# A change to a kernel

A Trainium2 kernel in Tile. Each change is traced through the code before it is run; then its result is given, and at the end why.

## The inputs

From the reference program:

~~~python
kernel_name = 'mk_conv_preact_d2_conv_nchw512_8a238e'
~~~

The reference program's inputs, by name, type and shape:

~~~text
x: float32 [8, 512, 32, 32]
L0_conv_cv1_w: float32 [512, 512, 1, 1]
L0_conv_cv1_bn: float32 [4, 512]
L0_conv_cv2_w: float32 [512, 1024, 1, 1]
L0_conv_cv2_bn: float32 [4, 512]
L0_conv_m_cv1_w: float32 [2, 256, 256, 3, 3]
L0_conv_m_cv1_bn: float32 [2, 4, 256]
L0_conv_m_qkv_w: float32 [2, 768, 256, 1, 1]
L0_conv_m_rw: float32 [2, 1, 4, 64, 1, 32]
L0_conv_m_rh: float32 [2, 1, 4, 64, 32, 1]
L0_conv_m_cv2_w: float32 [2, 256, 256, 1, 1]
L0_conv_m_cv2_bn: float32 [2, 4, 256]
L1_conv_conv: float32 [512, 512, 1, 1]
L1_conv_S: float32 [512, 16]
L1_conv_T: float32 [512, 16]
~~~

## The kernel

This version passes the check below. Lines that stand in the diff are not repeated here, as marked.

~~~python
from contextlib import ExitStack
import concourse.bass as bass
import concourse.tile as tile
from concourse import mybir
from concourse.bass import ts
from concourse.masks import make_identity
from concourse._compat import with_exitstack
F32 = mybir.dt.float32
AF = mybir.ActivationFunctionType
ALU = mybir.AluOpType
AX = mybir.AxisListType
PSUM = bass.MemoryType.PSUM
P = 128
NB = 8
CT = 4
IT = 2
F = 32
HW = F * F
HALF = 512
# ... lines 20 to 83 stand in the diff
    nc.gpsimd.memset(ones, 1.0)
    mhalf = const.tile([P, BN_ALL], F32, name="mhalf")
    nc.gpsimd.memset(mhalf, -0.5)
    gmat = const.tile([P, P], F32, name="gmat")
    nc.gpsimd.memset(gmat, 1.0 / 16.0)
# ... lines 89 to 118 stand in the diff
            nc.vector.tensor_copy(self.gm, ps[:, :CT])
            self.d = small.tile([P, CT], F32, tag="gd", name=f"gd_{self.name}")
            nc.vector.tensor_tensor(self.d, self.mv[:, :, 0], self.gm, ALU.subtract)
            nc.vector.tensor_tensor(self.d, self.d, self.d, ALU.mult)
            nc.vector.tensor_tensor(self.d, self.d, self.mv[:, :, 1], ALU.add)
        def var(self):
            ps = bank(f"gv_{self.name}")
            nc.tensor.matmul(ps[:, :CT], gmat, self.d, start=True, stop=True)
            v = small.tile([P, CT], F32, tag="gv", name=f"gvs_{self.name}")
            nc.vector.tensor_scalar_add(v, ps[:, :CT], 1e-5)
# ... lines 129 to 322 stand in the diff
        nc.vector.tensor_copy(gi, gi_i)
        full = [P, 2 * CT, NG]
        sc = s_sb.rearrange("p a k g -> p (a k) g")
        cols = small.tile([P, 4, 2 * CT], F32, tag="cols", bufs=1, name="cols")
        top, rsum, gain, idx = (cols[:, j] for j in range(4))
        def wide(v):
            return v.unsqueeze(2).to_broadcast(full)
        e, oh, lower = scr[:, 1], scr[:, 2], scr[:, 3]
        nc.vector.tensor_reduce(top, sc, AX.X, ALU.max)
        nc.vector.tensor_tensor(e, sc, wide(top), ALU.subtract)
        nc.scalar.activation(e, e, AF.Exp)
        nc.vector.tensor_reduce(rsum, e, AX.X, ALU.add)
        nc.vector.reciprocal(rsum, rsum)
        nc.vector.tensor_tensor(e, e, wide(rsum), ALU.mult)
        nc.vector.tensor_reduce(gain, e, AX.X, ALU.max)
        nc.vector.tensor_tensor(oh, e, wide(gain), ALU.is_equal)
        nc.vector.tensor_tensor(oh, oh, gi, ALU.mult)
# ... lines 340 to 346 stand in the diff
                nc.tensor.transpose(ps[:NG, ts(k, P)], oh[:, CT * a + k], ident)
            nc.vector.tensor_copy(oht[:, a], ps[:NG])
# ... lines 349 to 355 stand in the diff
        )
        rank = small.tile([P, CT], F32, tag="rank", bufs=1, name="rank")
        for k in range(CT):
            ps = bank(f"rank_{k}")
            terms = [(ones, lower[:, CT + c]) for c in range(CT)] + [(ones, oh[:, CT + c]) for c in range(k)]
            terms.append((tri, oh[:, CT + k]))
            for n, (w, rhs) in enumerate(terms):
# ... lines 363 to 422 stand in the diff
    from concourse.bass_utils import run_bass_kernel_spmd
    a = {k: np.asarray(v) for k, v in inputs.items()}
    def tiled(w):
        w = w.reshape(*w.shape[:-2], -1, P, w.shape[-1])
# ... lines 427 to 440 stand in the diff
        "rw": a["L0_conv_m_rw"].reshape(NBLK, IT, P, F).transpose(2, 0, 1, 3),
        "rh": a["L0_conv_m_rh"].reshape(NBLK, IT, P, F).transpose(2, 0, 1, 3),
        "conv": tiled(a["L1_conv_conv"][:, :, 0, 0]),
        "s": tiled(a["L1_conv_S"]),
        "t": tiled(a["L1_conv_T"]),
    }
    nc = bacc.Bacc("TRN2", target_bir_lowering=False, num_devices=1)
    given, args = {}, []
    for name, v in arrays.items():
# ... lines 450 to 457 stand in the diff
~~~

## The check

Each version is built for the chip and then run in the instruction-level simulator with its race detector on. The run must end, and the outputs must be finite and agree with the reference within bounds. A version can fail by a data race, a semaphore race, a deadlock, NaN or inf, wrong values, a read of memory that it has not written, or a refusal by the build. The simulator fills memory that was never written with NaN and refuses most reads of bytes that still belong to an earlier tile. Tile gives a tile its slot at its first write; tiles of one tag take their slots in the order in which the code first writes them, while other ready work may be reordered; a deadlock over slots is found when the kernel is built. The race detector takes semaphore waits and drains, with what follows from them, as order. Queue order serves between TensorE's matmuls and transposes, except in the row-tile case below; on another engine it does not order a compute instruction's write after an earlier compute instruction's read, whatever the distance. It also counts as data races, when nothing orders them, two engines on one PSUM bank and 32-partition quadrant, reads included; two matmuls from different row tiles of one tiling mode into one bank and quadrant; and two Pool instructions in which different Q7 cores both read or both write the same 16 partitions, the cores being counted from each operand's start partition. A wait on an engine's compute instruction covers its earlier compute instructions. Most reads of SBUF or PSUM bytes last written under another tensor's name are refused, padding included.

## Change 1, to the kernel above

~~~diff
--- before.py
+++ after.py
@@ -20,64 +20,54 @@
 NBLK = 2
 HD = 64
 NG = 16
-QB = 256
-KP = 4
+KT = 8
+NGR = 17
 BN_CV1, BN_CV2, BN_M1, BN_M2, BN_ALL = 0, 4, 8, 12, 16
 @with_exitstack
 def conv_preact_kernel(ctx: ExitStack, tc: tile.TileContext, x, cv1, cv2, mcv1, qkv, mcv2, bn, rw, rh, conv, s_in, t_in, out):
     nc = tc.nc
-    const = ctx.enter_context(tc.tile_pool(name="const", bufs=1))
-    big = ctx.enter_context(tc.tile_pool(name="big", bufs=6))
-    mid = ctx.enter_context(tc.tile_pool(name="mid", bufs=2))
-    stp = ctx.enter_context(tc.tile_pool(name="stp", bufs=9))
-    wst = ctx.enter_context(tc.tile_pool(name="wst", bufs=2))
-    xpool = ctx.enter_context(tc.tile_pool(name="xpool", bufs=8))
-    small = ctx.enter_context(tc.tile_pool(name="small", bufs=2))
-    ps_a = ctx.enter_context(tc.tile_pool(name="ps_a", bufs=2, space=PSUM))
-    ps_t = ctx.enter_context(tc.tile_pool(name="ps_t", bufs=2, space=PSUM))
-    ps_o = ctx.enter_context(tc.tile_pool(name="ps_o", bufs=2, space=PSUM))
-    def big_tile(name, shape=(P, 2, HW)):
-        return big.tile(list(shape), F32, tag="big", name=name)
-    def mid_tile(name, shape=(P, HW)):
-        return mid.tile(list(shape), F32, tag="mid", name=name)
-    def acc_tile(name):
-        return ps_a.tile([P, 2, HALF], F32, tag="acc", name=name)
+    stt = nc.vector.scalar_tensor_tensor
+    def pool(name, bufs, **kw):
+        return ctx.enter_context(tc.tile_pool(name=name, bufs=bufs, **kw))
+    const = pool("const", 1)
+    dram = pool("dram", 1, space=bass.MemoryType.DRAM)
+    small = pool("small", 2)
+    qkvp = pool("qkvp", 2)
+    stp = pool("stp", 9)
+    one = pool("one", 1)
+    wp = pool("wp", 4)
+    gx = pool("gx", 4)
+    gy = pool("gy", 4)
+    gr = pool("gr", 2)
+    tp = pool("tp", 3)
+    wt = pool("wt", 3)
+    ps_l = pool("ps_l", 1, space=PSUM)
+    ps_m = pool("ps_m", 1, space=PSUM)
+    ps_o = pool("ps_o", 1, space=PSUM)
+    ps_f = pool("ps_f", 3, space=PSUM)
+    def pair(p, tag, name):
+        return p.tile([P, 2, HALF], F32, tag=tag, name=name)
     def bank(name):
-        return ps_t.tile([P, HALF], F32, tag="bank", name=name)
-    def whole(ps):
-        return ps.rearrange("p h n -> p (h n)")
-    def rows(ap):
-        return ap.rearrange("p (r c) -> p r c", c=F)
-    def load_x(n):
-        tiles = []
-        for k in range(CT):
-            t = xpool.tile([P, HW], F32, tag="x", name=f"x_{n}_{k}")
-            nc.sync.dma_start(out=t, in_=x[n, ts(k, P), :])
-            tiles.append(t)
-        return tiles
-    xs = load_x(0)
+        return ps_f.tile([P, HALF], F32, tag="bank", name=name)
+    def half_tile(name):
+        return tp.tile([P, HALF], F32, tag="t", name=name)
+    def flat(t):
+        return t.rearrange("p a b -> p (a b)")
+    def load(dst, src):
+        nc.sync.dma_start(out=dst, in_=src)
+    def weights(name, shape, src):
+        t = wp.tile([P, *shape], F32, tag="w", name=name)
+        load(t, src)
+        return t
     bn_sb = const.tile([P, 4, BN_ALL], F32, name="bn_sb")
-    nc.scalar.dma_start(out=bn_sb, in_=bn)
-    w_cv1 = const.tile([P, CT, 512], F32, name="w_cv1")
-    nc.scalar.dma_start(out=w_cv1, in_=cv1)
     s_sb = const.tile([P, 2, CT, NG], F32, name="s_sb")
-    nc.scalar.dma_start(out=s_sb[:, 0], in_=s_in)
-    nc.scalar.dma_start(out=s_sb[:, 1], in_=t_in)
-    w_qkv = [const.tile([P, IT, 768], F32, name=f"w_qkv_{i}") for i in range(NBLK)]
-    w_m2 = [const.tile([P, IT, 256], F32, name=f"w_m2_{i}") for i in range(NBLK)]
     rw_sb = const.tile([P, NBLK, IT, F], F32, name="rw_sb")
     rh_sb = const.tile([P, NBLK, IT, F], F32, name="rh_sb")
-    def load_weights():
-        nc.scalar.dma_start(out=w_qkv[0], in_=qkv[0])
-        nc.scalar.dma_start(out=rw_sb, in_=rw)
-        nc.scalar.dma_start(out=rh_sb, in_=rh)
-        nc.scalar.dma_start(out=w_m2[0], in_=mcv2[0])
-        nc.sync.dma_start(out=w_qkv[1], in_=qkv[1])
-        nc.sync.dma_start(out=w_m2[1], in_=mcv2[1])
-    def stream(name, source, shape):
-        t = wst.tile([P, *shape], F32, tag="wst", name=name)
-        nc.sync.dma_start(out=t, in_=source)
-        return t
+    w_m1 = [[dram.tile([P, IT, IT, 3, P], F32, name=f"w_m1_{i}_{r}") for r in range(6)] for i in range(NBLK)]
+    w_l1 = [dram.tile([P, CT, 256], F32, name=f"w_l1_{c}") for c in range(2)]
+    r_dram = [dram.tile([P, IT, HW], F32, name=f"r_{i}") for i in range(NBLK)]
+    y_dram = [[dram.tile([P, IT, HW], F32, name=f"y_{n}_{j}") for j in range(4)] for n in range(NB)]
+    x2_dram = [dram.tile([P, 2, CT, HALF], F32, name=f"x2_{n}") for n in range(NB)]
     ident = const.tile([P, P], F32, name="ident")
     make_identity(nc, ident)
     ones = const.tile([P, P], F32, name="ones")
@@ -89,30 +79,28 @@
     g3 = gmat.rearrange("p (g e) -> p g e", e=16)
     nc.gpsimd.affine_select(out=g3, in_=g3, pattern=[[-16, 8], [0, 16]], compare_op=ALU.is_ge, fill=0.0, base=0, channel_multiplier=1)
     nc.gpsimd.affine_select(out=g3, in_=g3, pattern=[[16, 8], [0, 16]], compare_op=ALU.is_ge, fill=0.0, base=15, channel_multiplier=-1)
-    ypad = [const.tile([P, IT, F + 2, F + 2], F32, name=f"ypad{i}") for i in range(NBLK)]
-    for t in ypad:
-        nc.vector.memset(t, 0.0)
-    def inside(i, k):
-        return ypad[i][:, k, 1 : F + 1, 1 : F + 1]
+    ybuf = const.tile([P, IT, F + 4, F], F32, name="ybuf")
+    nc.vector.memset(ybuf, 0.0)
+    planes = [const.tile([P, NGR, F + 2], F32, name=f"plane{j}") for j in range(4)]
+    for t in planes:
+        nc.gpsimd.memset(t, 0.0)
+    plane_count = [0]
+    def y_rows(c, h):
+        return ybuf[:, c, 1 + 16 * h : 17 + 16 * h].rearrange("p r x -> p (r x)")
     bn_s = const.tile([P, BN_ALL], F32, name="bn_s")
     bn_b = const.tile([P, BN_ALL], F32, name="bn_b")
-    nc.vector.tensor_scalar_add(bn_b, bn_sb[:, 3], 1e-3)
-    nc.gpsimd.tensor_tensor(bn_s, bn_b, mhalf, ALU.pow)
-    nc.vector.tensor_tensor(bn_s, bn_s, bn_sb[:, 0], ALU.mult)
-    nc.vector.tensor_tensor(bn_b, bn_sb[:, 2], bn_s, ALU.mult)
-    nc.vector.tensor_tensor(bn_b, bn_sb[:, 1], bn_b, ALU.subtract)
     def bn_silu(dst, src, col):
         nc.scalar.activation(dst, src, AF.Silu, bias=bn_b[:, col : col + 1], scale=bn_s[:, col : col + 1])
     class GroupNorm:
-        def __init__(self, name, tiles):
-            self.name, self.tiles = name, tiles
-            self.mv = small.tile([P, CT, 2], F32, tag="mv", name=f"mv_{name}")
-        def stats(self, k):
-            st = small.tile([P, 2, 6], F32, tag="st", name=f"st_{self.name}_{k}")
-            for h in range(2):
-                nc.vector.bn_stats(st[:, h], self.tiles[k][:, ts(h, HALF)])
-            nc.vector.bn_aggr(self.mv[:, k], st.rearrange("p h s -> p (h s)"))
+        def __init__(self, name):
+            self.name = name
+            self.st = small.tile([P, CT, 2, 6], F32, tag="st", bufs=3, name=f"st_{name}")
+        def stats(self, k, h, src):
+            nc.vector.bn_stats(self.st[:, k, h], src)
         def mean(self):
+            self.mv = small.tile([P, CT, 2], F32, tag="mv", name=f"mv_{self.name}")
+            for k in range(CT):
+                nc.vector.bn_aggr(self.mv[:, k], self.st[:, k].rearrange("p h s -> p (h s)"))
             ps = bank(f"gm_{self.name}")
             nc.tensor.matmul(ps[:, :CT], gmat, self.mv[:, :, 0], start=True, stop=True)
             self.gm = small.tile([P, CT], F32, tag="gm", name=f"gms_{self.name}")
@@ -129,194 +117,319 @@
             self.rstd = small.tile([P, CT], F32, tag="gr", name=f"gr_{self.name}")
             nc.gpsimd.tensor_tensor(self.rstd, v, mhalf[:, :CT], ALU.pow)
             self.off = small.tile([P, CT], F32, tag="go", name=f"go_{self.name}")
-            nc.vector.scalar_tensor_tensor(self.off, self.gm, -1.0, self.rstd, ALU.mult, ALU.mult)
-        def apply(self):
-            xn = [big_tile(f"xn_{self.name}_{j}") for j in range(2)]
-            for k in range(CT):
-                nc.vector.tensor_scalar(
-                    xn[k // 2][:, k % 2], self.tiles[k], self.rstd[:, k : k + 1], self.off[:, k : k + 1], ALU.mult, ALU.add
+            stt(self.off, self.gm, -1.0, self.rstd, ALU.mult, ALU.mult)
+        def apply(self, k, dst, src):
+            nc.vector.tensor_scalar(dst, src, self.rstd[:, k : k + 1], self.off[:, k : k + 1], ALU.mult, ALU.add)
+    def accumulate(ps, terms):
+        for n, (w, moving) in enumerate(terms):
+            nc.tensor.matmul(ps, w, moving, start=(n == 0), stop=(n == len(terms) - 1))
+            if n % 2 and n < len(terms) - 1:
+                yield 1.72
+        yield 1.72 if len(terms) % 2 == 0 else 0.86
+    class Image:
+        def __init__(self, n):
+            self.n = n
+        def load_x(self):
+            n = self.n
+            self.gn0 = GroupNorm(f"a{n}")
+            self.xs = {}
+            for h in range(2):
+                for kp in range(2):
+                    t = pair(gx, "gx", f"x_{n}_{h}_{kp}")
+                    load(t, x[n, kp, :, :, ts(h, HALF)])
+                    for k in range(2):
+                        self.gn0.stats(2 * kp + k, h, t[:, k])
+                    self.xs[h, kp] = t
+        def norm_x(self):
+            self.gn0.mean()
+            self.gn0.var()
+            for (h, kp), t in self.xs.items():
+                for k in range(2):
+                    self.gn0.apply(2 * kp + k, t[:, k], t[:, k])
+        def conv1(self, cp):
+            n = self.n
+            w = weights(f"w_cv1_{n}_{cp}", (CT, 256), cv1[cp])
+            for h in range(2):
+                for co in range(IT):
+                    ps = bank(f"cv1_{n}_{cp}_{co}_{h}")
+                    yield from accumulate(ps, [(w[:, k, ts(co, P)], self.xs[h, k // 2][:, k % 2]) for k in range(CT)])
+                    dst = half_tile(f"y0_{n}_{co}_{h}") if cp == 0 else y_rows(co, h)
+                    bn_silu(dst, ps, BN_CV1 + IT * cp + co)
+                    load(y_dram[n][cp][:, co, ts(h, HALF)], dst)
+        def conv3(self, i):
+            n = self.n
+            name = f"{n}_{i}"
+            groups = ybuf.rearrange("p c r x -> p (c r x)").rearrange("p (g r x) -> p g r x", r=4, x=F)
+            d = [groups[:, 0:NGR, r] for r in range(4)] + [groups[:, 1 : NGR + 1, r] for r in range(2)]
+            def temp(nm):
+                return wt.tile([P, NGR, F], F32, tag="wt", name=f"{nm}_{name}")
+            def plane():
+                plane_count[0] += 1
+                return planes[plane_count[0] % 4]
+            def inner(u):
+                return u[:, :, 1 : F + 1]
+            def product(r, u):
+                w = weights(f"w_m1_{name}_{r}", (IT, IT, 3, P), w_m1[i][r])
+                ps = bank(f"m1_{name}_{r}")
+                terms = [(c, dx) for c in range(IT) for dx in range(3)]
+                for co in range(IT):
+                    for j, (c, dx) in enumerate(terms):
+                        nc.tensor.matmul(
+                            ps[:, ts(co, 256)].rearrange("p (t x) -> p t x", x=F),
+                            w[:, co, c, dx],
+                            u[:, 9 * c : 9 * c + 8, dx : dx + F],
+                            start=(j == 0),
+                            stop=(j == len(terms) - 1),
+                        )
+                        if j % 3 == 2 and (co, j) != (1, 5):
+                            yield 1.33
+                yield 1.33
+                self.ps = ps
+            z = self.z = qkvp.tile([P, IT, HW], F32, tag="z", bufs=1, name=f"z_{name}")
+            y4 = z.rearrange("p c (t j x) -> p (c t) j x", j=4, x=F)
+            y = [y4[:, :, j] for j in range(4)]
+            def tx(ap):
+                return ap.rearrange("p (g x) -> p g x", x=F)
+            mm, ss, dd = (pair(gx, "gx", f"{q}_{name}") for q in ("mm", "ss", "dd"))
+            a, b = temp("a"), temp("b")
+            stt(a, d[2], -4.0, d[4], ALU.mult, ALU.add)
+            stt(b, d[1], -4.0, d[3], ALU.mult, ALU.add)
+            u1, u2 = plane(), plane()
+            nc.vector.tensor_tensor(inner(u1), a, b, ALU.add)
+            nc.vector.tensor_tensor(inner(u2), a, b, ALU.subtract)
+            a, b = temp("a2"), temp("b2")
+            nc.vector.tensor_tensor(a, d[4], d[2], ALU.subtract)
+            nc.vector.tensor_tensor(b, d[3], d[1], ALU.subtract)
+            u3, u4 = plane(), plane()
+            stt(inner(u3), b, 2.0, a, ALU.mult, ALU.add)
+            stt(inner(u4), b, -2.0, a, ALU.mult, ALU.add)
+            yield from product(1, u1)
+            nc.scalar.copy(mm[:, 0], self.ps)
+            yield from product(2, u2)
+            u0, u5 = plane(), plane()
+            nc.gpsimd.tensor_tensor(inner(u0), d[0], d[2], ALU.subtract)
+            nc.gpsimd.tensor_tensor(inner(u5), d[5], d[3], ALU.subtract)
+            stt(inner(u0), inner(u0), 4.0, a, ALU.mult, ALU.add)
+            stt(inner(u5), b, -4.0, inner(u5), ALU.mult, ALU.add)
+            nc.vector.tensor_tensor(ss[:, 0], mm[:, 0], self.ps, ALU.add)
+            nc.vector.tensor_tensor(dd[:, 0], mm[:, 0], self.ps, ALU.subtract)
+            yield from product(3, u3)
+            nc.scalar.copy(mm[:, 1], self.ps)
+            yield from product(4, u4)
+            nc.vector.tensor_tensor(ss[:, 1], mm[:, 1], self.ps, ALU.add)
+            nc.vector.tensor_tensor(dd[:, 1], mm[:, 1], self.ps, ALU.subtract)
+            stt(y[1], tx(dd[:, 1]), 2.0, tx(dd[:, 0]), ALU.mult, ALU.add)
+            stt(y[2], tx(ss[:, 1]), 4.0, tx(ss[:, 0]), ALU.mult, ALU.add)
+            nc.vector.tensor_tensor(ss[:, 0], ss[:, 0], ss[:, 1], ALU.add)
+            stt(dd[:, 0], dd[:, 1], 8.0, dd[:, 0], ALU.mult, ALU.add)
+            yield from product(0, u0)
+            nc.vector.tensor_tensor(y[0], tx(self.ps), tx(ss[:, 0]), ALU.add)
+            yield from product(5, u5)
+            nc.vector.tensor_tensor(y[3], tx(self.ps), tx(dd[:, 0]), ALU.add)
+            for co in range(IT):
+                bn_silu(z[:, co], z[:, co], BN_M1 + IT * i + co)
+        def project(self, i):
+            name = f"{self.n}_{i}"
+            z = self.z
+            self.q = qkvp.tile([P, IT, HW], F32, tag="q", name=f"q_{name}")
+            self.k = qkvp.tile([P, IT, HW], F32, tag="k", name=f"k_{name}")
+            self.v = qkvp.tile([P, KT, 256], F32, tag="v", name=f"v_{name}")
+            load(self.k, r_dram[i])
+            w = weights(f"w_qkv_{name}", (IT, 768), qkv[i])
+            for hp in range(IT):
+                for sel in (1, 0):
+                    for h in range(2):
+                        ps = bank(f"qk_{name}_{hp}_{sel}_{h}")
+                        yield from accumulate(
+                            ps, [(w[:, c, ts(IT * sel + hp, P)], z[:, c, ts(h, HALF)]) for c in range(IT)]
+                        )
+                        if sel == 0:
+                            nc.scalar.mul(self.q[:, hp, ts(h, HALF)], ps, HD**-0.5)
+                        else:
+                            dst = self.k[:, hp, ts(h, HALF)]
+                            nc.vector.tensor_tensor(dst, ps, dst, ALU.add)
+                if hp == 0:
+                    for j2 in range(KT // 2):
+                        ps = bank(f"v_{name}_{j2}")
+                        for j in range(2):
+                            for c in range(IT):
+                                nc.tensor.matmul(
+                                    ps[:, ts(j, 256)],
+                                    z[:, c, ts(2 * j2 + j, P)],
+                                    w[:, c, 512:768],
+                                    start=(c == 0),
+                                    stop=(c == IT - 1),
+                                )
+                        yield 1.77
+                        nc.scalar.copy(flat(self.v[:, 2 * j2 : 2 * j2 + 2]), ps)
+        def conv_m2(self, i):
+            n = self.n
+            name = f"{n}_{i}"
+            w = weights(f"w_m2_{name}", (IT, 256), mcv2[i])
+            q = self.q
+            for h in range(2):
+                res = pair(gr, "gr", f"res_{name}_{h}")
+                load(res, y_dram[n][1 + i][:, :, ts(h, HALF)])
+                for co in range(IT):
+                    ps = bank(f"m2_{name}_{co}_{h}")
+                    yield from accumulate(ps, [(w[:, c, ts(co, P)], q[:, c, ts(h, HALF)]) for c in range(IT)])
+                    t = half_tile(f"m2s_{name}_{co}_{h}")
+                    bn_silu(t, ps, BN_M2 + IT * i + co)
+                    dst = y_rows(co, h) if i == 0 else res[:, co]
+                    nc.vector.tensor_tensor(dst, res[:, co], t, ALU.add)
+                    load(y_dram[n][2 + i][:, co, ts(h, HALF)], dst)
+        def conv2(self, h):
+            n = self.n
+            if h == 0:
+                self.gn1 = GroupNorm(f"b{n}")
+            ys = []
+            for j in range(4):
+                t = pair(gy, "gy", f"y_{n}_{h}_{j}")
+                load(t, y_dram[n][j][:, :, ts(h, HALF)])
+                ys.append(t)
+            for cp in range(2):
+                res = pair(gr, "gr", f"xr_{n}_{h}_{cp}")
+                load(res, x[n, cp, :, :, ts(h, HALF)])
+                for c in range(2):
+                    co = 2 * cp + c
+                    w = weights(f"w_cv2_{n}_{h}_{co}", (2 * CT, P), cv2[co])
+                    ps = bank(f"cv2_{n}_{h}_{co}")
+                    yield from accumulate(ps, [(w[:, k], ys[k // 2][:, k % 2]) for k in range(2 * CT)])
+                    t = half_tile(f"cv2s_{n}_{h}_{co}")
+                    bn_silu(t, ps, BN_CV2 + co)
+                    nc.vector.tensor_tensor(res[:, c], res[:, c], t, ALU.add)
+                    self.gn1.stats(co, h, res[:, c])
+                load(x2_dram[n][:, h, 2 * cp : 2 * cp + 2], res)
+        def norm_x2(self):
+            self.gn1.mean()
+            self.gn1.var()
+        def last(self, h):
+            n = self.n
+            x2, xn = [], []
+            for kp in range(2):
+                t = pair(gy, "gy", f"x2_{n}_{h}_{kp}")
+                load(t, x2_dram[n][:, h, 2 * kp : 2 * kp + 2])
+                u = pair(gy, "gy", f"xn_{n}_{h}_{kp}")
+                for k in range(2):
+                    self.gn1.apply(2 * kp + k, u[:, k], t[:, k])
+                x2.append(t)
+                xn.append(u)
+            for cp in range(2):
+                w = weights(f"w_l1_{n}_{h}_{cp}", (CT, 256), w_l1[cp])
+                for c in range(2):
+                    ps = bank(f"l1_{n}_{h}_{2 * cp + c}")
+                    yield from accumulate(ps, [(w[:, k, ts(c, P)], xn[k // 2][:, k % 2]) for k in range(CT)])
+                    nc.vector.tensor_tensor(x2[cp][:, c], ps, x2[cp][:, c], ALU.add)
+                load(out[n, cp, :, :, ts(h, HALF)], x2[cp])
+    class Unit:
+        def __init__(self, im, i, hp, half):
+            self.name = f"{im.n}_{i}_{hp}_{half}"
+            self.im, self.hp, self.half = im, hp, half
+            self.st, self.mx = [], None
+        def begin(self):
+            self.q, self.k, self.v = self.im.q, self.im.k, self.im.v
+        def logits(self, t):
+            if t == 0:
+                self.begin()
+            lg = pair(ps_l, "lg", f"lg_{self.name}_{t}")
+            for h in range(2):
+                r = slice(HD * h, HD * h + HD)
+                nc.tensor.matmul(
+                    lg[:, h], self.k[r, self.hp, ts(t, P)], self.q[r, self.hp, ts(self.half, HALF)], start=True, stop=True
                 )
-            return xn
-    def accumulate(ps, terms):
-        for n, (w, rhs) in enumerate(terms):
-            for h in range(2):
-                moving = rhs(h)
-                dst = ps[:, h]
-                if len(moving.shape) == 3:
-                    dst = rows(dst)
-                nc.tensor.matmul(dst, w, moving, start=(n == 0), stop=(n == len(terms) - 1))
-    def flat(t):
-        return lambda h: t[:, ts(h, HALF)]
-    def window(i, k, dy, dx):
-        return lambda h: ypad[i][:, k, 16 * h + dy : 16 * h + dy + 16, dx : dx + F]
-    def conv1(n, xn, after=()):
-        y0 = big_tile(f"y0_{n}")
-        for co in range(CT):
-            ps = acc_tile(f"cv1_{n}_{co}")
-            accumulate(ps, [(w_cv1[:, k, ts(co, P)], flat(xn[k // 2][:, k % 2])) for k in range(CT)])
-            if co < IT:
-                bn_silu(y0[:, co], whole(ps), BN_CV1 + co)
-            else:
-                bn_silu(inside(0, co - IT), rows(whole(ps)), BN_CV1 + co)
-            if co < len(after):
-                after[co]()
-        return y0
-    class Unit:
-        def __init__(self, name, q, k, vt, hp, iq):
-            self.name = f"{name}_{hp}_{iq}"
-            self.q, self.k, self.vt, self.hp, self.iq = q, k, vt, hp, iq
-            self.st, self.mx, self.acc = [], None, None
-        def logits(self, t):
-            ps = acc_tile(f"lg_{self.name}_{t}")
-            for kt in range(2):
-                for h in range(2):
-                    r = slice(HD * h, HD * h + HD)
-                    nc.tensor.matmul(
-                        ps[:, h, ts(kt, QB)],
-                        self.k[r, self.hp, ts(2 * t + kt, P)],
-                        self.q[r, self.hp, ts(self.iq, QB)],
-                        start=True,
-                        stop=True,
-                    )
-            st = stp.tile([P, 2, 2, QB], F32, tag="st", name=f"st_{self.name}_{t}")
-            nc.scalar.copy(st.rearrange("p h k i -> p (h k i)"), whole(ps))
+            st = pair(stp, "st", f"st_{self.name}_{t}")
+            nc.scalar.copy(flat(st), flat(lg))
             self.st.append(st)
             if t == 1:
-                self.mx = stp.tile([P, 2, 2, QB], F32, tag="mx", bufs=1, name=f"mx_{self.name}")
-                nc.vector.tensor_tensor(self.mx, self.st[0], st, ALU.max)
+                self.mx = pair(one, "mx", f"mx_{self.name}")
+                nc.vector.tensor_tensor(flat(self.mx), flat(self.st[0]), flat(lg), ALU.max)
             elif t > 1:
-                nc.vector.tensor_tensor(self.mx, self.mx, st, ALU.max)
-        def maximum(self):
-            top = self.mx[:, :, 0]
-            nc.vector.tensor_tensor(top, top, self.mx[:, :, 1], ALU.max)
-            mt = bank(f"mt_{self.name}").rearrange("p (c i) -> p c i", i=P)
-            for c in range(4):
-                nc.tensor.transpose(mt[:, c], self.mx[:, c // 2, 0, ts(c % 2, P)], ident)
-            nm = small.tile([P, 4], F32, tag="nm", name=f"nm_{self.name}")
-            nc.vector.tensor_reduce(nm, mt, AX.X, ALU.max, negate=True)
-            self.mb = bank(f"mb_{self.name}")
-            for c in range(4):
-                nc.tensor.transpose(self.mb[:, ts(c, P)], nm[:, c : c + 1].to_broadcast([P, P]), ident)
+                nc.vector.tensor_tensor(flat(self.mx), flat(self.mx), flat(lg), ALU.max)
+        def top(self):
+            self.nm = small.tile([P, 2, 4], F32, tag="nm", name=f"nm_{self.name}")
+            for h in range(2):
+                mt = bank(f"mt_{self.name}_{h}").rearrange("p (c i) -> p c i", i=P)
+                for c in range(4):
+                    nc.tensor.transpose(mt[:, c], self.mx[:, h, ts(c, P)], ident)
+                nc.vector.tensor_reduce(self.nm[:, h], mt, AX.X, ALU.max, negate=True)
+        def spread(self):
+            self.mb = pair(ps_m, "mb", f"mb_{self.name}")
+            for h in range(2):
+                for c in range(4):
+                    nc.tensor.transpose(self.mb[:, h, ts(c, P)], self.nm[:, h, c : c + 1].to_broadcast([P, P]), ident)
         def soften(self, t):
-            st = self.st[t]
-            mb = self.mb.rearrange("p (h i) -> p h i", i=QB).unsqueeze(2).to_broadcast([P, 2, 2, QB])
-            nc.vector.tensor_tensor(st, st, mb, ALU.add)
-            one = st.rearrange("p h k i -> p (h k i)")
-            nc.scalar.activation(one, one, AF.Exp)
+            st = flat(self.st[t])
+            nc.vector.tensor_tensor(st, st, flat(self.mb), ALU.add)
+            nc.scalar.activation(st, st, AF.Exp)
             if t == 1:
-                self.acc = stp.tile([P, 2, 2, QB], F32, tag="acc", bufs=1, name=f"sum_{self.name}")
-                nc.gpsimd.tensor_tensor(self.acc, self.st[0], st, ALU.add)
+                self.acc = pair(one, "acc", f"sum_{self.name}")
+                nc.gpsimd.tensor_tensor(flat(self.acc), flat(self.st[0]), st, ALU.add)
             elif t > 1:
-                nc.gpsimd.tensor_tensor(self.acc, self.acc, st, ALU.add)
+                nc.gpsimd.tensor_tensor(flat(self.acc), flat(self.acc), st, ALU.add)
         def values(self, t):
             if t == 0:
-                self.po = ps_o.tile([P, 2, QB], F32, tag="po", name=f"po_{self.name}")
-            for kt in range(2):
-                for h in range(2):
-                    c0 = P * self.hp + HD * h
-                    nc.tensor.matmul(
-                        self.po[HD * h : HD * h + HD, 0],
-                        self.vt[:, 2 * t + kt, c0 : c0 + HD],
-                        self.st[t][:, h, kt],
-                        start=(t == 0 and kt == 0),
-                        stop=(t == KP - 1 and kt == 1),
-                    )
+                self.po = ps_o.tile([P, HALF], F32, tag="po", name=f"po_{self.name}")
+            for h in range(2):
+                c0 = P * self.hp + HD * h
+                nc.tensor.matmul(
+                    self.po[HD * h : HD * h + HD],
+                    self.v[:, t, c0 : c0 + HD],
+                    self.st[t][:, h],
+                    start=(t == 0),
+                    stop=(t == KT - 1),
+                )
         def finish(self):
-            half = self.acc[:, :, 0]
-            nc.gpsimd.tensor_tensor(half, half, self.acc[:, :, 1], ALU.add)
-            for h in range(2):
-                nc.tensor.matmul(
-                    self.po[HD * h : HD * h + HD, 1], ones[:, :HD], self.acc[:, h, 0], start=True, stop=True
-                )
-            rb = small.tile([P, QB], F32, tag="rb", name=f"rb_{self.name}")
-            nc.vector.reciprocal(rb, self.po[:, 1])
-            nc.vector.tensor_tensor(self.q[:, self.hp, ts(self.iq, QB)], self.po[:, 0], rb, ALU.mult)
-    def attention(name, q, k, vt):
-        units = [Unit(name, q, k, vt, hp, iq) for hp in range(IT) for iq in range(HW // QB)]
-        for t in range(KP):
-            units[0].logits(t)
-        units[0].maximum()
-        for u, nxt in zip(units, units[1:] + [None]):
-            for t in range(KP):
-                if nxt:
-                    nxt.logits(t)
-                u.soften(t)
-                u.values(t)
-            if nxt:
-                nxt.maximum()
-            u.finish()
-    def block(n, i, after=()):
-        name = f"{n}_{i}"
-        z = big_tile(f"z_{name}")
-        k = big_tile(f"k_{name}")
+            den = bank(f"den_{self.name}")
+            for h in range(2):
+                nc.tensor.matmul(den[HD * h : HD * h + HD], ones[:, :HD], self.acc[:, h], start=True, stop=True)
+            rb = small.tile([P, HALF], F32, tag="rb", bufs=1, name=f"rb_{self.name}")
+            nc.vector.reciprocal(rb, den)
+            nc.vector.tensor_tensor(self.q[:, self.hp, ts(self.half, HALF)], self.po, rb, ALU.mult)
+    def small_parameters():
+        nc.scalar.dma_start(out=bn_sb, in_=bn)
+        nc.scalar.dma_start(out=rw_sb, in_=rw)
+        nc.scalar.dma_start(out=rh_sb, in_=rh)
+        nc.scalar.dma_start(out=s_sb[:, 0], in_=s_in)
+        nc.scalar.dma_start(out=s_sb[:, 1], in_=t_in)
+        nc.vector.tensor_scalar_add(bn_b, bn_sb[:, 3], 1e-3)
+        nc.gpsimd.tensor_tensor(bn_s, bn_b, mhalf, ALU.pow)
+        nc.vector.tensor_tensor(bn_s, bn_s, bn_sb[:, 0], ALU.mult)
+        nc.vector.tensor_tensor(bn_b, bn_sb[:, 2], bn_s, ALU.mult)
+        nc.vector.tensor_tensor(bn_b, bn_sb[:, 1], bn_b, ALU.subtract)
+    def positions(i):
         for hp in range(IT):
+            t = pair(stp, "st", f"r_{i}_{hp}")
             nc.gpsimd.tensor_tensor(
-                rows(k[:, hp]),
+                flat(t).rearrange("p (r c) -> p r c", c=F),
                 rw_sb[:, i, hp].unsqueeze(1).to_broadcast([P, F, F]),
                 rh_sb[:, i, hp].unsqueeze(2).to_broadcast([P, F, F]),
                 ALU.add,
             )
+            load(r_dram[i][:, hp], flat(t))
+    def transform_weights(i):
         for co in range(IT):
-            w_m1 = stream(f"w_m1_{name}_{co}", mcv1[i, co], (IT, 9, P))
-            ps = acc_tile(f"m1_{name}_{co}")
-            accumulate(ps, [(w_m1[:, c, t], window(i, c, t // 3, t % 3)) for c in range(IT) for t in range(9)])
-            bn_silu(z[:, co], whole(ps), BN_M1 + IT * i + co)
-            if co < len(after):
-                after[co]()
-        q = big_tile(f"q_{name}")
-        for hp in range(IT):
-            for sel in range(2):
-                ps = acc_tile(f"qk_{name}_{hp}_{sel}")
-                accumulate(ps, [(w_qkv[i][:, c, ts(IT * sel + hp, P)], flat(z[:, c])) for c in range(IT)])
-                if sel == 0:
-                    nc.scalar.mul(q[:, hp], whole(ps), HD**-0.5)
-                else:
-                    nc.vector.tensor_tensor(k[:, hp], whole(ps), k[:, hp], ALU.add)
-        vt = big_tile(f"vt_{name}", (P, HW // P, 256))
-        for j4 in range(2):
-            ps = acc_tile(f"v_{name}_{j4}")
-            for j in range(4):
-                for c in range(IT):
-                    nc.tensor.matmul(
-                        ps[:, j // 2, ts(j % 2, 256)],
-                        z[:, c, ts(4 * j4 + j, P)],
-                        w_qkv[i][:, c, 512:768],
-                        start=(c == 0),
-                        stop=(c == IT - 1),
-                    )
-            dst = vt[:, 4 * j4 : 4 * j4 + 4].rearrange("p j c -> p (j c)")
-            if j4 == 0:
-                nc.vector.tensor_copy(dst, whole(ps))
-            else:
-                nc.scalar.copy(dst, whole(ps))
-        attention(name, q, k, vt)
-        y = None if i < NBLK - 1 else big_tile(f"y3_{n}")
-        for co in range(IT):
-            ps = acc_tile(f"m2_{name}_{co}")
-            accumulate(ps, [(w_m2[i][:, c, ts(co, P)], flat(q[:, c])) for c in range(IT)])
-            t = mid_tile(f"m2s_{name}_{co}")
-            bn_silu(t, whole(ps), BN_M2 + IT * i + co)
-            dst = inside(i + 1, co) if y is None else rows(y[:, co])
-            nc.vector.tensor_tensor(dst, inside(i, co), rows(t), ALU.add)
-        return y
-    def conv2(n, tiles, y0, y3, gn):
-        for co in range(CT):
-            w_cv2 = stream(f"w_cv2_{n}_{co}", cv2[co], (2 * CT, P))
-            ps = acc_tile(f"cv2_{n}_{co}")
-            terms = [(w_cv2[:, c], flat(y0[:, c])) for c in range(IT)]
-            for i in range(NBLK):
-                terms += [(w_cv2[:, IT * (i + 1) + c], window(i, c, 1, 1)) for c in range(IT)]
-            terms += [(w_cv2[:, IT * 3 + c], flat(y3[:, c])) for c in range(IT)]
-            accumulate(ps, terms)
-            t = mid_tile(f"cv2s_{n}_{co}")
-            bn_silu(t, whole(ps), BN_CV2 + co)
-            nc.vector.tensor_tensor(tiles[co], tiles[co], t, ALU.add)
-            gn.stats(co)
-    w_l1 = const.tile([P, CT, 512], F32, name="w_l1")
+            def piece(nm):
+                return flat(pair(stp, "st", f"{nm}_{i}_{co}"))[:, : IT * 3 * P]
+            w0, w1, w2 = (piece(f"raw{dy}") for dy in range(3))
+            for dy, t in enumerate((w0, w1, w2)):
+                load(t, mcv1[i, co, dy])
+            a, e, g1, c, f, g3 = (piece(nm) for nm in ("ga", "ge", "g1", "gc", "gf", "g3"))
+            nc.scalar.mul(a, w1, 1.0 / 6.0)
+            nc.gpsimd.tensor_tensor(e, w0, w2, ALU.add)
+            stt(g1, e, -1.0 / 6.0, a, ALU.mult, ALU.subtract)
+            stt(e, e, -1.0 / 6.0, a, ALU.mult, ALU.add)
+            nc.scalar.mul(a, w0, 0.25)
+            nc.scalar.mul(c, w1, 1.0 / 12.0)
+            stt(f, w0, 0.25, w2, ALU.mult, ALU.add)
+            stt(g3, f, 1.0 / 6.0, c, ALU.mult, ALU.add)
+            stt(f, f, 1.0 / 6.0, c, ALU.mult, ALU.subtract)
+            for r, t in enumerate((a, g1, e, g3, f, w2)):
+                load(w_m1[i][r][:, co].rearrange("p c t o -> p (c t o)"), t)
     def last_weights():
-        weff = big_tile("weff", (P, CT, 512))
-        nc.sync.dma_start(out=weff, in_=conv)
-        scr = mid_tile("scr", (P, 8, 2 * CT, NG))
+        weff = [pair(stp, "st", f"weff_{j}") for j in range(2)]
+        for j in range(2):
+            load(weff[j], conv[:, 2 * j : 2 * j + 2])
+        scr = flat(pair(stp, "st", "scr")).rearrange("p (a k g) -> p a k g", a=8, g=NG)
         gi = scr[:, 0]
         gi_i = scr[:, 7].bitcast(mybir.dt.int32)
         nc.gpsimd.iota(gi_i, pattern=[[0, 2 * CT], [1, NG]], base=-NG, channel_multiplier=0)
@@ -340,7 +453,7 @@
         nc.vector.tensor_reduce(idx, oh, AX.X, ALU.min)
         nc.vector.tensor_tensor(oh, gi, wide(idx), ALU.is_equal)
         nc.vector.tensor_tensor(lower, gi, wide(idx), ALU.is_gt)
-        oht = mid_tile("oht", (NG, 2, HALF))
+        oht = pair(stp, "st", "oht")[:NG]
         for a in range(2):
             ps = bank(f"oht_{a}")
             for k in range(CT):
@@ -349,7 +462,8 @@
         for k in range(CT):
             ps = bank(f"mask_{k}")
             nc.tensor.matmul(ps, oht[:, 1, ts(k, P)], oht[:, 0], start=True, stop=True)
-            nc.vector.scalar_tensor_tensor(weff[:, k], weff[:, k], gain[:, CT + k : CT + k + 1], ps, ALU.mult, ALU.mult)
+            wk = weff[k // 2][:, k % 2]
+            stt(wk, wk, gain[:, CT + k : CT + k + 1], ps, ALU.mult, ALU.mult)
         tri = small.tile([P, P], F32, tag="tri", bufs=1, name="tri")
         nc.gpsimd.affine_select(
             out=tri, in_=ones, pattern=[[1, P]], compare_op=ALU.is_gt, fill=0.0, base=0, channel_multiplier=-1
@@ -363,60 +477,132 @@
                 nc.tensor.matmul(ps[:, :NG], w, rhs, start=(n == 0), stop=(n == len(terms) - 1))
             nc.vector.tensor_tensor(e[:, k], ps[:, :NG], oh[:, CT + k], ALU.mult)
         nc.vector.tensor_reduce(rank, e[:, :CT], AX.X, ALU.add)
-        io = mid_tile("io", (P, 2, HALF))
+        io = pair(stp, "st", "io")
         io_i = io[:, 1].bitcast(mybir.dt.int32)
         nc.gpsimd.iota(io_i, pattern=[[1, HALF]], base=0, channel_multiplier=0)
         nc.vector.tensor_copy(io[:, 0], io_i)
-        perm = big_tile("perm", (P, CT, 512))
+        perm = [pair(stp, "st", f"perm_{j}") for j in range(2)]
         for k in range(CT):
-            nc.vector.tensor_scalar(perm[:, k], io[:, 0], rank[:, k : k + 1], None, ALU.is_equal)
-        w1 = big_tile("w1", (P, CT, 512))
+            nc.vector.tensor_scalar(perm[k // 2][:, k % 2], io[:, 0], rank[:, k : k + 1], None, ALU.is_equal)
+        w1 = [pair(stp, "st", f"w1_{j}") for j in range(2)]
         for o in range(CT):
             ps = bank(f"w1_{o}")
             for k in range(CT):
-                nc.tensor.matmul(ps, perm[:, k, ts(o, P)], weff[:, k], start=(k == 0), stop=(k == CT - 1))
-            nc.vector.tensor_copy(w1[:, o], ps)
+                nc.tensor.matmul(
+                    ps, perm[k // 2][:, k % 2, ts(o, P)], weff[k // 2][:, k % 2], start=(k == 0), stop=(k == CT - 1)
+                )
+            nc.vector.tensor_copy(w1[o // 2][:, o % 2], ps)
         for i in range(CT):
             ps = bank(f"w2_{i}")
             for k in range(CT):
-                nc.tensor.matmul(ps, w1[:, k, ts(i, P)], perm[:, k], start=(k == 0), stop=(k == CT - 1))
-            nc.vector.tensor_scalar(w_l1[:, i], ps, gain[:, i : i + 1], None, ALU.mult)
-    def last_conv(n, tiles, gn):
-        xn = gn.apply()
-        for co in range(CT):
-            ps = acc_tile(f"l1_{n}_{co}")
-            accumulate(ps, [(w_l1[:, k, ts(co, P)], flat(xn[k // 2][:, k % 2])) for k in range(CT)])
-            nc.vector.tensor_tensor(tiles[co], whole(ps), tiles[co], ALU.add)
-            nc.sync.dma_start(out=out[n, ts(co, P), :], in_=tiles[co])
-    gn0 = GroupNorm("a0", xs)
-    for k in range(CT):
-        gn0.stats(k)
-    gn0.mean()
-    gn0.var()
-    load_weights()
-    y0 = conv1(0, gn0.apply())
+                nc.tensor.matmul(
+                    ps, w1[k // 2][:, k % 2, ts(i, P)], perm[k // 2][:, k % 2], start=(k == 0), stop=(k == CT - 1)
+                )
+            t = half_tile(f"wl_{i}")
+            nc.vector.tensor_scalar(t, ps, gain[:, i : i + 1], None, ALU.mult)
+            for c in range(2):
+                load(w_l1[c][:, i], t[:, ts(c, 256)])
+    images = [Image(n) for n in range(NB)]
+    slots = []
+    for p in range(0, NB, 2):
+        slots += [(images[p], 0), (images[p + 1], 0), (images[p], 1), (images[p + 1], 1)]
+    units = [Unit(im, i, hp, half) for im, i in slots for hp in range(IT) for half in range(2)]
+    def run(g):
+        for _ in g:
+            pass
+    def background(im):
+        yield 28.0, im.conv2(0)
+        yield 28.0, im.conv2(1)
+        def tail(h):
+            if h == 0:
+                im.norm_x2()
+            yield from im.last(h)
+        yield 14.0, tail(0)
+        yield 14.0, tail(1)
+    queue = []
+    def call(f, *a):
+        f(*a)
+        return
+        yield
+    def slot_filler(s):
+        todo = []
+        if s + 1 < len(slots):
+            im, i = slots[s + 1]
+            if i == 0:
+                todo += [(0.0, call(im.load_x)), (0.0, call(im.norm_x))]
+                todo += [(14.0, im.conv1(1)), (14.0, im.conv1(0))]
+            else:
+                todo += [(7.0, im.conv_m2(0))]
+            todo += [(32.0, im.conv3(i)), (21.0, im.project(i))]
+        needed = sum(c for c, _ in todo)
+        if s > 0 and slots[s - 1][1] == 1:
+            im = slots[s - 1][0]
+            todo.append((7.0, im.conv_m2(1)))
+            queue.extend(background(im))
+        total = sum(c for c, _ in todo)
+        target = 116.0 if s < len(slots) - 1 else 1e9
+        extra = []
+        while queue and total + queue[0][0] <= target + 10.0:
+            c, g = queue.pop(0)
+            extra.append((c, g))
+            total += c
+        if s + 1 < len(slots) and slots[s + 1][1] == 1 and extra:
+            todo[1:1] = extra[:1]
+            todo += extra[1:]
+            needed += extra[0][0]
+        else:
+            todo += extra
+        return needed, total, todo
+    small_parameters()
+    images[0].load_x()
+    transform_weights(0)
+    images[0].norm_x()
+    run(images[0].conv1(1))
+    run(images[0].conv1(0))
+    positions(0)
     last_weights()
-    for n in range(NB):
-        last = n == NB - 1
-        nxt = None if last else load_x(n + 1)
-        block(n, 0)
-        if last:
-            y3 = block(n, 1)
-        else:
-            gn0 = GroupNorm(f"a{n + 1}", nxt)
-            for k in range(CT):
-                gn0.stats(k)
-            y3 = block(n, 1, after=(gn0.mean, gn0.var))
-            xn = gn0.apply()
-        gn1 = GroupNorm(f"b{n}", xs)
-        conv2(n, xs, y0, y3, gn1)
-        if last:
-            gn1.mean()
-            gn1.var()
-        else:
-            y0 = conv1(n + 1, xn, after=(lambda: None, gn1.mean, gn1.var))
-        last_conv(n, xs, gn1)
-        xs = nxt
+    run(images[0].conv3(0))
+    transform_weights(1)
+    positions(1)
+    run(images[0].project(0))
+    for t in range(KT):
+        units[0].logits(t)
+    for s in range(len(slots)):
+        needed, total, todo = slot_filler(s)
+        state = {"done": 0.0}
+        def filler():
+            for _, g in todo:
+                for cost in g:
+                    state["done"] += cost
+                    yield
+        fill = filler()
+        def advance(share):
+            goal = max(share * total, min(1.0, share / 0.72) * needed + 0.1)
+            while state["done"] < goal:
+                if next(fill, "end") == "end":
+                    break
+        steps = 4 * (KT + 2)
+        for j in range(4):
+            u = units[4 * s + j]
+            nxt = units[4 * s + j + 1] if 4 * s + j + 1 < len(units) else None
+            base = j * (KT + 2)
+            u.top()
+            advance((base + 1) / steps)
+            u.spread()
+            for t in range(KT):
+                advance((base + 1.5 + t) / steps)
+                u.soften(t)
+                u.values(t)
+                if nxt:
+                    nxt.logits(t)
+            u.finish()
+            advance((base + KT + 2) / steps)
+        for _ in fill:
+            pass
+    im = images[NB - 1]
+    run(im.conv_m2(1))
+    for _, g in list(queue) + list(background(im)):
+        run(g)
 def kernel(**inputs):
     import numpy as np
     import concourse.bacc as bacc
@@ -427,14 +613,16 @@
         return np.swapaxes(w, -3, -2)
     def bn_cols(p):
         return p.reshape(4, -1, P).transpose(2, 0, 1)
+    def halves(w):
+        return w.reshape(P, -1, 2, 256).transpose(2, 0, 1, 3)
     m1, m2 = a["L0_conv_m_cv1_bn"], a["L0_conv_m_cv2_bn"]
     bns = [a["L0_conv_cv1_bn"], a["L0_conv_cv2_bn"], *m1, *m2]
-    taps = a["L0_conv_m_cv1_w"].reshape(NBLK, IT, P, IT, P, 9).transpose(0, 1, 4, 3, 5, 2)
+    taps = a["L0_conv_m_cv1_w"].reshape(NBLK, IT, P, IT, P, 3, 3).transpose(0, 1, 5, 4, 3, 6, 2)
     arrays = {
-        "x": a["x"].reshape(NB, 512, HW),
-        "cv1": tiled(a["L0_conv_cv1_w"][:, :, 0, 0].T),
+        "x": a["x"].reshape(NB, 2, 2, P, HW).transpose(0, 1, 3, 2, 4),
+        "cv1": halves(tiled(a["L0_conv_cv1_w"][:, :, 0, 0].T)),
         "cv2": a["L0_conv_cv2_w"][:, :, 0, 0].reshape(CT, P, 2 * CT, P).transpose(0, 3, 2, 1),
-        "mcv1": taps,
+        "mcv1": taps.reshape(NBLK, IT, 3, P, IT * 3 * P),
         "qkv": tiled(a["L0_conv_m_qkv_w"][:, :, :, 0, 0].transpose(0, 2, 1)),
         "mcv2": tiled(a["L0_conv_m_cv2_w"][:, :, :, 0, 0].transpose(0, 2, 1)),
         "bn": np.concatenate([bn_cols(p) for p in bns], axis=2),
@@ -450,8 +638,8 @@
         v = np.ascontiguousarray(v)
         given[f"in_{name}"] = v
         args.append(nc.dram_tensor(f"in_{name}", v.shape, mybir.dt.from_np(v.dtype), kind="ExternalInput").ap())
-    args.append(nc.dram_tensor("out_0", (NB, 512, HW), F32, kind="ExternalOutput").ap())
+    args.append(nc.dram_tensor("out_0", (NB, 2, P, 2, HW), F32, kind="ExternalOutput").ap())
     with tile.TileContext(nc) as tc:
         conv_preact_kernel(tc, *args)
     r = run_bass_kernel_spmd(nc, [given], core_ids=[0])
-    return r.results[0]["out_0"].reshape(NB, 512, F, F)
+    return r.results[0]["out_0"].transpose(0, 1, 3, 2, 4).reshape(NB, 512, F, F)
~~~

### Trace

**1. Hunks.**
- Constants and pools: new pools, `qkvp` (2 slots per tag, `z` 1), `stp` 9, `ps_l` 1, `ps_m` 1, `ps_o` 1, `ps_f` 3, and a DRAM pool for `w_m1`, `w_l1`, `r`, `y`, `x2`.
- `ypad` becomes one `ybuf` and four `planes`.
- GroupNorm: statistics per half, `apply` per tile.
- `Image`: `conv1`, `conv3` (row transform), `project`, `conv_m2`, `conv2`, `last`, as generators.
- `Unit`: 512-wide halves, 8 key tiles.
- `transform_weights`, `positions` and `last_weights` use `stp`.
- The driver: `slots`, `slot_filler`, `advance`.
- Host layouts of x, cv1, mcv1 and out.

**2. PSUM.** `lg` is 2 banks × 1, `mb` 2 × 1, `po` 1 × 1, `bank` 1 × 3. The sum is 8 banks, which fills the 8 exactly. In `logits` the two row tiles (partitions 0 and 64) write `lg[:, 0]` and `lg[:, 1]`, which are different banks. `po` and `den` use partitions 0-63 and 64-127, so one group's start leaves the other's quadrants alone, as the Trainium skill's PSUM page describes for quadrants.

**3. SBUF, in bytes per partition.** With each tile rounded up to 128:
- const 22,656, in which `ybuf` is 9,216 and the planes 4 × 2,432
- `qkvp` 7 × 8,192 = 57,344; `stp` 36,864; `one` 8,192; `wp` 4 × 6,144 = 24,576
- `gx` 16,384; `gy` 16,384; `gr` 8,192; `tp` 6,144; `wt` 3 × 2,176 = 6,528
- `small` about 5,376

The total is about 208,640. The Trainium skill's SBUF page gives roughly 208 KiB usable, 212,992, so it fits narrowly. A hidden tile in `small` could add a little.

**4. Arithmetic of `conv3`.** Are the transforms right? `a = d4-4d2`, `b = d3-4d1`, so u1 = a+b and u2 = a-b. Then u3,u4 = (d4-d2) ± 2(d3-d1), u0 = 4(d0-d2)+(d4-d2), and u5 = d5-d3-4(d3-d1). These are the six F(4,3) rows. The weights a, g1, e, g3, f, w2 are g0/4, -(g0+g1+g2)/6, -(g0-g1+g2)/6, g0/24 ± g1/12 + g2/6, and g2. The outputs use dd, ss with 2, 4, 8, as required. `ybuf` has 72 rows, or 18 groups; channel 1 begins at group 9, matching `u[:, 9 * c : 9 * c + 8]`. Group 16 reads groups 16 and 17, in bounds. The zero rows come from the memset, and plane columns 0 and 33 stay zero. The values agree.

**5. `st` slots.** Are nine enough? Unit 0 holds 8; `nxt.logits(0)` takes the ninth. `nxt.logits(1)` needs `st[0]`, last read by `soften(1)` (`self.acc` from `self.st[0]`), which comes before it. `transform_weights` writes 3 + 6 = 9 per `co`. `last_weights` has weff 2, scr, oht, io, perm 2, w1 2 = 9. `mx` is rewritten at `nxt.logits(1)`, after `u.top()`. All close.

**6. `gx`, `wt`, planes.** `xs` takes 4 of 4 `gx`, read last in `conv1(0)`, before `mm`, `ss`, `dd`. `b2` takes `a`'s slot after u2. u0 and u5 reuse the planes of u1 and u2, whose products are earlier in the code.

**7. `q` slots, run over slots s.** `self.q = qkvp.tile([P, IT, HW], F32, tag="q", ...)` has 2 slots, A and B. Readers of a q tile are its units, then `conv_m2`. `slots` is (im0,0), (im1,0), (im0,1), (im1,1), (im2,0), and so on.
- Before the loop: `project(0)` of im0 writes q_0_0 in A.
- s=0: `im1.project(0)` writes q_1_0 in B.
- s=1: the todo is `im0.conv_m2(0)`, then conv3, then project. q_0_0 is read first, so q_0_1 takes A.
- s=2: `im1.conv_m2(0)` comes before `im1.project(1)`, so q_1_1 takes B.
- s=3: `slots[4]` is (im2,0), so the todo is load_x, norm_x, conv1(1), conv1(0), conv3(0), project(0). Only then does `todo.append((7.0, im.conv_m2(1)))` run for `slots[2]`, im0.

At s=3, A holds q_0_1, whose last reader is `im0.conv_m2(1)`, and B holds q_1_1, which the current units are still using. q_2_0 has its first write in `project`, before that reader in the code.

**8. Can reordering rescue it?** q_2_0 waits for a later reader, but other ready work may move ahead. Does `im0.conv_m2(1)` become ready? It needs `ps = bank(f"m2_{name}_{co}_{h}")`, tag `bank`, 3 slots, first written in code order. In `project`:
- hp=0, sel=1: two banks, drained into `k`. The `k` slot is free, since the units of s=2 have ended.
- hp=0, sel=0: banks qk_2_0_0_0_0 and qk_2_0_0_0_1 are filled. Each is drained only by `nc.scalar.mul(self.q[...], ps, HD**-0.5)`, which cannot run, since q_2_0 has no slot. Two banks are held.
- The `v` banks and those of hp=1, sel=1 pass one by one through the third bank, as do any `mt` or `den` banks of the running units.
- hp=1, sel=0: h=0 takes the third bank and is also undrained. h=1 needs a fourth.

The m2 bank's first write stands behind that fourth bank. So the fourth bank waits for a drain into q_2_0, q_2_0 waits for the release of q_0_1, that release waits for the m2 matmuls, and those wait for a bank behind the fourth. The cycle is closed.

**9. Does anything move `conv_m2(1)` earlier?** The splice `todo[1:1] = extra[:1]` applies only when `slots[s + 1][1] == 1`, and here it is 0; besides, `extra` carries only background work. `filler` walks `todo` in order. `advance` only sets the pace. So project precedes conv_m2(1) whatever the shares are.

**10. Remaining places.** `w_m1[1]` is written by `transform_weights(1)` before im0's conv3(1). `w_l1` is written in `last_weights` before `last`. `y_dram[n][0..3]` are written by conv1 and conv_m2 before conv2 reads them. Each vector instruction quoted has at most one PSUM input, and the Pool operands are in SBUF. Nothing else stands out.

**11. Weighing.** Steps 7 to 9 give a cycle over the slots of `q` and `bank` at s=3, independent of schedule, and it is met while the kernel is built, before any simulation. The space total of step 3 is the only rival for an earlier failure, and it fits. The forecast is a deadlock at build.

Verdict before the run: it deadlocks (chance of passing: 6 in 100).

### Result

The version deadlocked.

~~~text
DeadlockException: Deadlock detected!
Tile xr_0_0_0_3658 (needed by I-3659, InstDMACopy from kernel.py::57) is waiting for a slot of tag 'gr' of pool 'gr' (bufs=2); all of that tag's slots are held by res_0_1_0_3587, res_0_1_1_3620.
Tile w_cv2_0_0_2_3747 (needed by I-3748, InstDMACopy from kernel.py::57) is waiting for a slot of tag 'w' of pool 'wp' (bufs=4); all of that tag's slots are held by w_cv2_0_0_0_3660, w_cv2_0_0_1_3694, w_m2_0_1_3585, w_qkv_2_0_3440.
Tile q_2_0_3436 (needed by I-3472, InstActivation from kernel.py::247) is waiting for a slot of tag 'q' of pool 'qkvp' (bufs=2); all of that tag's slots are held by q_0_1_1971, q_1_1_2659.
Tile qk_2_0_1_0_1_3570 (needed by I-3571, InstMatmult from kernel.py::125) is waiting for a slot of tag 'bank' of pool 'ps_f' (bufs=3); all of that tag's slots are held by qk_2_0_0_0_0_3469, qk_2_0_0_0_1_3473, qk_2_0_1_0_0_3555.
Tile k_2_1_5137 (needed by I-5139, InstDMACopy from kernel.py::57) is waiting for a slot of tag 'k' of pool 'qkvp' (bufs=2); all of that tag's slots are held by k_2_0_3437, k_3_0_4310.
If the tiles on a line above must be live at the same time, raise bufs= for their tag or give some of them another tag.
  line 642, in kernel: with tile.TileContext(nc) as tc:
~~~

## Trying a fix

Steps 7 to 9 found this fault. `q_2_0` waits while `q_0_1` and `q_1_1` hold both `q` slots; `qk_2_0_1_0_1` is the fourth bank of step 8. A repair can put the last reader of `q_0_1` ahead of `project`, counted in `needed`.

~~~diff
--- before.py
+++ after.py
@@ -535,9 +535,9 @@
                 todo += [(7.0, im.conv_m2(0))]
             todo += [(32.0, im.conv3(i)), (21.0, im.project(i))]
-        needed = sum(c for c, _ in todo)
         if s > 0 and slots[s - 1][1] == 1:
             im = slots[s - 1][0]
-            todo.append((7.0, im.conv_m2(1)))
+            todo.insert(0, (7.0, im.conv_m2(1)))
             queue.extend(background(im))
+        needed = sum(c for c, _ in todo)
         total = sum(c for c, _ in todo)
         target = 116.0 if s < len(slots) - 1 else 1e9
~~~

At s=3 and s=4, and likewise later, `conv_m2(1)` now reads the old q before `project` writes the new one. It needs no new `q` slot and does not write `ybuf`. `needed` grows from 81 to 88, so `project` is still complete before the next slot's `logits(0)`. The splice never falls in the same s. The space total is unchanged. The risk left is a race or wrong value that the build deadlock hid. Chance of passing: 85 in 100.

The patched version passed the check.

The run confirms that the deadlock at s=3 is gone and that no second fault stood behind it in this check; the patched version was not run on a chip. The patch cures the fault and keeps the change. It gives up a later place for `conv_m2(1)`: its tiles of shared tags now come before those of `norm_x`, `conv1` and `conv3`, although only `project` needs it first. The same `append` made the slip at s=4 and at the later s that load a new image; no other line of the driver queues the last reader of a q tile behind the write that reuses its slot.

## Why change 1 failed

The deciding rule comes from the check's text: tiles of one tag are first written in code order, so ready work may move ahead only until it needs a tile of a tag whose earlier tiles are stuck. Before the change, `block` ran its attention and then its m2 products on the same q before the next block began. The readers of a q tile therefore all stood before the next q, whose tag `big` also had six slots.

On a chip. The build stops while the instructions are being ordered, so no program exists and nothing reaches a chip.

The trace in hindsight. The forecast was right, and by the real cause. Steps 7 and 8 decided it, and the message names the tiles that they predict. Step 9 correctly ruled out the splice, since `slots[4]` has block index 0.

Recounted, step 2 gives 2 + 2 + 1 + 3 = 8 banks, and the sizes listed in step 3 add up to 208,640 bytes. Step 3's open doubt, "A hidden tile in `small` could add a little", is settled by the patched version, which changes only the order of `todo` and the sum in `needed`, leaves every pool as it was, and passes the build.

To carry over. When a change interleaves work from several images through a filler list, run each rotating tag across consecutive slots and check that the last reader of the tile being replaced is queued before the new tile's first write. Where it is not, check whether any tag that the later reader also needs, in PSUM or SBUF, has earlier tiles that cannot get a slot until the new tile is written, or has all its slots held by tiles that cannot be released until then; such tiles keep that reader from moving ahead.
